# A change to a kernel

A Trainium2 kernel in raw Bass. Each change is traced through the code before it is run; then its result is given, and at the end why.

## The inputs

From the reference program:

~~~python
kernel_name = 'mk_gnn_resnorm_d4_gnn_r64_0a89d3'
~~~

The reference program's inputs, by name, type and shape:

~~~text
x: float32 [100000, 48]
src: int32 [25000]
dst: int32 [25000]
edge_attr_40: float32 [25000, 40]
edge_attr_48: float32 [25000, 48]
edge_weight: float32 [25000]
node_type_119: int32 [100000]
node_vec: float32 [100000]
L0_gnn_eps: float32 [1]
L1_gnn_W: float32 [48, 48]
L1_gnn_b: float32 [48]
L2_gnn_W: float32 [48, 48]
L2_gnn_b: float32 [48]
L3_gnn_W1: float32 [48, 40]
L3_gnn_b1: float32 [48]
L3_gnn_W2: float32 [48, 48]
L3_gnn_b2: float32 [48]
L3_gnn_emb: float32 [119, 32]
L3_gnn_adaptW: float32 [32, 32]
L3_gnn_gamma: float32 [48]
L3_gnn_beta: float32 [48]
~~~

## The kernel

This version passes the check below. Parts that the changes do not touch are left out, as marked.

~~~python
from contextlib import ExitStack, contextmanager
import concourse.bass as bass
from concourse import mybir
P = 128
D = 48
N = 100000
CN = 784
NP = P * CN
E = 25000
CE = 196
EP = P * CE
R = 28
H = 14
NBLK = CE // R
# ... lines 15 to 22 left out
Z = 120
# ... lines 24 to 43 left out
    def __init__(self, sem, step=1):
        self.sem, self.step, self.n, self.turn = sem, step, 0, 0
    def add(self):
        self.n += self.step
        return self.step
    def up(self, times=1):
        self.n += self.step * times
        return self.now()
# ... lines 52 to 66 left out
        before = {c: c.n for c in per}
# ... lines 68 to 75 left out
def bass_gnn(nc, A, OUT):
    ALU, ACT, X = mybir.AluOpType, mybir.ActivationFunctionType, mybir.AxisListType.X
    ctx = ExitStack()
    with ctx:
# ... lines 80 to 101 left out
        MG = sb("MG", [P, 1 + CE, D])
        M = MG[:, 1:1 + CE, :]
        XD = sb("XD", [P, CE, XW])
        XS = XD[:, :, 0:D]
# ... lines 106 to 110 left out
        du = sb("du", [P, 2, R, D])
        sq = sb("sq", [P, 2, R, D])
# ... lines 113 to 115 left out
        hT = sb("hT", [98, 2, 512])
        w1c = sb("w1c", [98, 96])
        mu = sb("mu", [P, 2, R])
        var = sb("var", [P, 2, R])
        std = sb("std", [P, 2, R])
# ... lines 121 to 128 left out
        pre = sb("pre", [P, CE])
# ... lines 130 to 145 left out
        w1b = sb("w1b", [97, 96])
        w2b = sb("w2b", [97, 96])
# ... lines 148 to 153 left out
        rows = sb("rows", [P, 3, D])
# ... lines 155 to 160 left out
        rbc = sb("rbc", [P, D])
# ... lines 162 to 166 left out
        su = sub[:, :, :].rearrange("p h w -> p (h w)")[:, 0:R * D].rearrange("p (c d) -> p c d", d=D)
# ... lines 168 to 202 left out
        ring4 = ring[:, :, :, :].rearrange("p h c w -> p (h c w)")[:, 0:4 * H * D].rearrange(
# ... lines 204 to 206 left out
        PS = ctx.enter_context(nc.psum_tensor("PS", [P, 8 * 512], F32))
        psT0, psT1, psA, psB, psC, psO0, psG, psS = (PS[:, k * 512:(k + 1) * 512] for k in range(8))
        psT = [psT0, psT1]
        psO = [psO0, psA, psB, psC, psS]
        muP = psG[:, 384:384 + 2 * R].rearrange("p (h c) -> p h c", h=2)
        srsP = psG[:, 440:440 + 2 * R].rearrange("p (h c) -> p h c", h=2)
        t0P = psS[:, 0:CE]
# ... lines 214 to 219 left out
        ROWS = tuple(f"rows{c}" for c in range(CE // H))
        S = {n: sem(n) for n in (
            "dve", "act", "pool",
            "look", "flag", "g_ld", "g_ask", "g_turned", "g_dve", "g_pool", "g_sorted", "g_places", "g_fill",
            "g_rows", "g_trans", "g_copied", "g_ea", "g_st", "g_free",
            "consts", "edges", "ea48", "init", "spread", "returned", "pool_turns", "pe_turns",
            "hot", "lane_ready", "lane_hot", "counted", "deg_done", "col_ready", "xa_ld0", "xa_ld1", "xa_done",
# ... lines 227 to 245 left out
        def _(sp):
# ... lines 247 to 259 left out
            for at, of in ((0, 0), (D + 1, D)):
                sp.dma_start(w1c[at:at + D, :], A["w1b"][of:of + D, :]).then_inc(consts.sem, consts.add())
            sp.dma_start(w1c[2 * D + 1:2 * D + 2, :], A["w1b"][2 * D:2 * D + 1, :]).then_inc(consts.sem, consts.add())
            for j, name in enumerate(("b2", "gamma", "beta")):
                sp.dma_start(rows[:, j, :], A[name].broadcast_to([P, D])).then_inc(consts.sem, consts.add())
            sp.dma_start(c2e[:, :], A["eps"].broadcast_to([P, 1])).then_inc(consts.sem, consts.add())
# ... lines 266 to 293 left out
            def load_edges(src, dst, weight, ea):
# ... lines 295 to 299 left out
                sp.dma_start(M, ea.rearrange("(p c) d -> p c d", p=P)).then_inc(ea48.sem, ea48.add())
# ... lines 301 to 402 left out
        def _(pool):
# ... lines 404 to 417 left out
            rows, xs_free = views(*ROWS), views("xs_free")[0]
            def gather_in_place(table, w, of, free=None):
                for c in range(CE // H):
                    if free:
                        pool.wait_ge(free.sem, free.up())
                    for t in range(c * H, c * H + H):
                        pool.indirect_dma_start(
                            XD[:, t, 0:w], None, table, bass.IndirectOffsetOnAxis(ap=of[:, t:t + 1], axis=0)
                                ).then_inc(rows[c].sem, rows[c].add())
# ... lines 427 to 432 left out
            def ring_used(h):
                pool.wait_ge(ring_read.sem, ring_read.up())
# ... lines 435 to 450 left out
            def scatter(table, rows_of=stage, halved=False):
                for c in range(CE // H):
                    h = c % 2
                    pool.wait_ge(rows_ready.sem, rows_ready.up())
                    for t in range(H):
                        if halved and c == 0 and t == H // 2:
                            pool.wait_ge(rows_ready.sem, rows_ready.up())
                        pool.indirect_dma_start(
                            table, bass.IndirectOffsetOnAxis(ap=put[:, c * H + t:c * H + t + 1], axis=0),
# ... lines 460 to 464 left out
            def sort_edges():
                g_own, g_fill, g_free = views("g_pool", "g_fill", "g_free")
                pool.wait_ge(S["g_places"], 1)
                with loop(pool, CE // H, {g_own: 1, g_fill: H, g_free: 1}) as c:
                    nc.gpsimd.tensor_copy(idx[:, 0, :], srcI[:, bass.ds(c * H, H)]).then_inc(g_own.sem, g_own.add())
                    pool.wait_ge(g_own.sem, g_own.now())
                    pool.sem_inc(S["pool_turns"], 1)
                    for t in range(H):
                        pool.indirect_dma_start(
                            ring[:, 0, t, 0:EW], None, A["erec"],
                            bass.IndirectOffsetOnAxis(ap=idx[:, 0, t:t + 1], axis=0)).then_inc(g_fill.sem, g_fill.add())
# ... lines 476 to 491 left out
            ring_read.n = CE // H
            pool.wait_ge(short_done.sem, short_done.up())
            scatter(X2)
            for h in range(2):
                pool.wait_ge(rec_st[h].sem, rec_st[h].up(NBLK))
# ... lines 497 to 500 left out
            pool.wait_ge(S["h2_st"], 16 * NBLK)
# ... lines 502 to 506 left out
        def _(act):
# ... lines 508 to 510 left out
            centered, var_ready, rows_new, scanned = views("centered", "var_ready", "rows_new", "scanned")
# ... lines 512 to 520 left out
            def before(c, h, to=maskT):
                nc.scalar.activation(terms[:, h, :, 0:1],
                                     MG[:, bass.ds(c * H, 1), :].rearrange("p c d -> p d c"), ACT.Copy
                                     ).then_inc(spread.sem, spread.add())
                nc.scalar.activation(to[:, :, 1:H + 1],
                                     cont[:, bass.ds(c * H, H)].unsqueeze(1).broadcast_to([P, D, H]),
                                     ACT.Copy).then_inc(spread.sem, spread.add())
            def give_back(c, h):
                act.wait_ge(scanned.sem, scanned.up())
                nc.scalar.activation(M[:, bass.ds(c * H, H), :],
                                     sums[:, h, :, 1:H + 1].rearrange("p d c -> p c d"), ACT.Copy
                                     ).then_inc(returned.sem, returned.add())
                act.wait_ge(returned.sem, returned.now())
            def squares(units):
                for h, u in units:
                    act.wait_ge(centered.sem, centered.up())
                    nc.scalar.activation(sq[:, h, :, :], u, ACT.Square).then_inc(S["squared"], 1)
            def roots(units, scale=1.0 / D):
                for h, u in units:
                    act.wait_ge(var_ready.sem, var_ready.up())
                    nc.scalar.activation(std[:, h, :], var[:, h, :], ACT.Sqrt, bias=lneps[:, 0:1],
                                         scale=scale).then_inc(S["std_ready"], 1)
            def norm(units, scale=1.0 / D):
                squares(units)
                roots(units, scale)
            def evacuate(groups=range(4), tall=96):
                for g in groups:
                    w = 256 if g == 3 else 512
                    act.wait_ge(trans.sem, trans.up())
                    nc.scalar.activation(hT[0:tall, g % 2, 0:w], psT[g % 2][0:tall, 0:w], ACT.Copy
                                         ).then_inc(S["hT_ready"], 1)
            def to_stage(of, i, halves=(0, 1)):
                if 0 in halves:
                    act.wait_ge(rows_new.sem, rows_new.up())
                for h in halves:
                    stage_free(h)
                    nc.scalar.activation(stage[:, h, :, :], of[:, bass.ds((2 * i + h) * H, H), :], ACT.Copy
# ... lines 558 to 561 left out
            pair = [(0, du[:, 0, :, :]), (1, du[:, 1, :, :])]
            xld = views("xa_ld0", "xa_ld1")
            def degrees(k):
                for h in range(2):
                    act.wait_ge(xld[h].sem, xld[h].up())
                    rows_of, cols = din[:, h, :].rearrange("p (c w) -> p c w", w=XW), bass.ds((k + h) * R, R)
                    nc.scalar.activation(rows_of[:, :, D + 2], cum[:, cols], ACT.Copy).then_inc(own.sem, own.add())
                    nc.scalar.activation(rows_of[:, :, D + 3], deg[:, cols], ACT.Copy).then_inc(own.sem, own.add())
# ... lines 570 to 590 left out
            for _ in range(DBLK // 2):
                norm(pair, c2s[:, 0:1])
            def to_stage1(c):
                if c % 2 == 0:
                    act.wait_ge(rows_new.sem, rows_new.up())
                h, cols = c % 2, bass.ds(c * H, H)
                stage_free(h)
                nc.scalar.activation(stage1[:, h, :, 0:D], XS[:, cols, :], ACT.Copy).then_inc(own.sem, own.add())
                nc.scalar.activation(stage1[:, h, :, D], XD[:, cols, D + 3], ACT.Copy).then_inc(own.sem, own.add())
                act.wait_ge(own.sem, own.now())
                act.sem_inc(S["rows_ready"], 1)
            for i in range(0, NBLK, 2):
                norm([(0, su[:, :, :])] + pair[1:] if i + 1 < NBLK else [(0, su[:, :, :])])
# ... lines 604 to 606 left out
            def short1(n):
# ... lines 608 to 610 left out
                evacuate(tall=97)
# ... lines 612 to 619 left out
            evacuate(tall=97)
# ... lines 621 to 644 left out
            def update():
                evacuate()
                norm(pair[:1])
            evacuate()
            for h, (a, b) in enumerate(FIRST):
                act.wait_ge(centered.sem, centered.up())
                nc.scalar.activation(sq[:, 0, a:b, :], du[:, 0, a:b, :], ACT.Square).then_inc(S["squared"], 1)
                act.wait_ge(var_ready.sem, var_ready.up())
                nc.scalar.activation(std[:, 0, a:b], var[:, 0, a:b], ACT.Sqrt, bias=lneps[:, 0:1], scale=1.0 / D
                                     ).then_inc(S["std_ready"], 1)
                act.wait_ge(rows_new.sem, rows_new.up())
                stage_free(h)
                nc.scalar.activation(stage[:, h, :, :], XS[:, h * H:(h + 1) * H, :], ACT.Copy).then_inc(S["rows_ready"], 1)
            for i in range(1, 4):
                update()
                to_stage(XS, i)
            update()
            update()
            to_stage(XS, 4)
            update()
            to_stage(XS, 5)
            to_stage(XS, 6, (0,))
# ... lines 667 to 669 left out
            for c in range(CE // H):
                h, cols = c % 2, slice(c * H, (c + 1) * H)
# ... lines 672 to 675 left out
                nc.scalar.activation(ring[:, h, :, D:RW], GX[:, cols, :], ACT.Copy).then_inc(own.sem, own.add())
                nc.scalar.activation(ring[:, h, :, 0:D], M[:, cols, :], ACT.Copy).then_inc(own.sem, own.add())
                act.wait_ge(own.sem, own.now())
                act.dma_start(recv[:, cols, :], ring[:, h, :, :]).then_inc(rec_st[h].sem, rec_st[h].add())
            to_stage(XS, 6, (1,))
            fill[0].n = fill[1].n = CE // 2 * 16
            rb_ld, h2_ready = views("rb_ld0", "rb_ld1"), views("h2_ready")[0]
            rb_st, (ring_read, h2_st) = views("rb_st0", "rb_st1"), views("ring_read", "h2_st")
            by_src = RECB.rearrange("(p c) w -> p c w", p=P)
            def dense_pair():
                squares(pair)
                for h in range(2):
                    act.wait_ge(var_ready.sem, var_ready.up())
                    nc.scalar.activation(std[:, h, :], var[:, h, :], ACT.Sqrt, bias=lneps[:, 0:1], scale=1.0 / D
                                         ).then_inc(own.sem, own.add())
                    nc.scalar.activation(std2[:, h, :], var[:, h, :], ACT.Sqrt, bias=eps2[:, 0:1],
                                         scale=(1.0 + EPS) / D).then_inc(own.sem, own.add())
                    act.wait_ge(own.sem, own.now())
                    act.sem_inc(S["std_ready"], 1)
                norm(pair)
            def records(c, h):
                cols = bass.ds(c * H, H)
                act.wait_ge(fill[h].sem, fill[h].up(H))
                act.dma_start(by_src[:, cols, :], ring[:, h, :, :]).then_inc(rb_st[h].sem, rb_st[h].add())
                nc.scalar.activation(nv[:, cols], ring[:, h, :, 2 * D], ACT.Copy).then_inc(own.sem, own.add())
                nc.scalar.activation(put4[:, cols], ring[:, h, :, PLACE], ACT.Copy).then_inc(own.sem, own.add())
                act.wait_ge(own.sem, own.now())
                act.sem_inc(S["ring_free"], 1)
                before(c, h)
                give_back(c, h)
            record_turn = {own: 4, scanned: 2, spread: 4, returned: 2, fill[0]: H, fill[1]: H, rb_st[0]: 1, rb_st[1]: 1}
            act.wait_ge(S["by_src"], 1)
            for i in range(REC_PAIRS):
                for h in range(2):
                    records(2 * i + h, h)
                dense_pair()
            for i in range(NBLK - REC_PAIRS):
                for h in range(2):
# ... lines 714 to 720 stand in the diff
                act.dma_start(back[:, h, :, :], by_src[:, bass.ds(c * H, H), :]).then_inc(rb_ld[h].sem, rb_ld[h].add())
            h2_rows = H2.rearrange("(p c) d -> p c d", p=P)
            for h in range(2):
                act.wait_ge(rb_st[h].sem, rb_st[h].now())
                load_back(h, h)
            for h in range(4):
                refill(h)
                act.sem_inc(S["h2_free"], 1)
            for i in range(NBLK):
                evacuate()
                cols = bass.ds(i * R, R)
                act.wait_ge(h2_ready.sem, h2_ready.up())
                act.dma_start(h2_rows[:, cols, :], M[:, cols, :]).then_inc(h2_st.sem, h2_st.add())
            for i in range(NBLK):
                norm(pair[:1])
                if i in SRC_PAIRS:
                    dense_pair()
            act.wait_ge(h2_st.sem, h2_st.now())
# ... lines 739 to 749 stand in the diff
                                     scale=1.0 / D).then_inc(S["std_ready"], 1)
                give_back(c, h)
                if not last:
                    load_back(c + 2, h)
            term_turn = {own: 2, scanned: 2, spread: 4, returned: 2, centered: 2, var_ready: 2, ring_read: 2,
                         rb_ld[0]: 1, rb_ld[1]: 1}
            for i in range(LAST_PAIRS):
                for h in range(2):
                    terms_of(2 * i + h, h)
                dense_pair()
            for i in range(NBLK - 1 - LAST_PAIRS):
# ... lines 761 to 764 left out
            for at, n in PIECES:
                for _ in range(2):
                    act.wait_ge(centered.sem, centered.up())
                    nc.scalar.activation(sq[:, 0, 0:n, :], halfP[:, 0:n, :], ACT.Square).then_inc(S["squared"], 1)
                    act.wait_ge(var_ready.sem, var_ready.up())
                    nc.scalar.activation(std[:, 0, 0:n], var[:, 0, 0:n], ACT.Sqrt, bias=lneps[:, 0:1], scale=1.0 / D
                                         ).then_inc(S["std_ready"], 1)
# ... lines 772 to 775 left out
                nc.scalar.activation(stage[:, h, off:off + n, :], XS[:, at:at + n, :], ACT.Copy
                                     ).then_inc(S["rows_ready"], 1)
        @block.tensor
        def _(pe):
            T = nc.tensor
            hot, ask, h_ready, hT_ready, mm_used = views("hot", "ask_pe", "h_ready", "hT_ready", "mm_used")
            ld = views("ld0", "ld1")
            pe.wait_ge(S["consts"], 16 * 25)
            pe.wait_ge(S["init"], 1)
            def flip():
                pe.wait_ge(ask.sem, ask.up())
                T.transpose(psG[0:D + 1, 0:P], tail[:, :], ident[:, :]).then_inc(S["pe_done"], 1)
# ... lines 788 to 800 stand in the diff
                    last.then_inc(S["trans"], 1)
                turn(0)
                turn(1)
                for k in range(4 * len(blocks)):
                    g = k % 4
                    pe.wait_ge(hT_ready.sem, hT_ready.up())
# ... lines 807 to 816 stand in the diff
                        if parts and k == 0:
                            pe.wait_ge(h_ready.sem, h_ready.up())
                        turn(k + 2)
            def sort_edges():
                g_ask, g_rows, g_copied = views("g_ask", "g_rows", "g_copied")
                for n in sort_turns()[0]:
                    pe.wait_ge(g_ask.sem, g_ask.up())
                    for h in range(2):
                        last = T.transpose(psT[0][:, h * P:(h + 1) * P], (vb, va)[n][:, h * P:(h + 1) * P], ident[:, :])
                    last.then_inc(S["g_turned"], 1)
                with loop(pe, CE // H, {g_rows: 1, g_copied: H}) as c:
                    pe.wait_ge(g_rows.sem, g_rows.up())
                    pe.sem_inc(S["pe_turns"], 1)
                    for t in range(H):
                        pe.wait_ge(g_copied.sem, g_copied.up())
                        pe.sem_inc(S["pe_turns"], 1)
                        T.transpose(psT[0][0:A_DIM, 0:P], ring[:, 0, t, D:D + A_DIM], ident[:, :]
# ... lines 834 to 839 left out
            T.matmul(psG[0:G, 0:Z], adT, embT, start=True, stop=True).then_inc(S["pe_done"], 1)
            pe.wait_ge(ask.sem, ask.up())
            T.matmul(psG[0:Z, 0:Z], embT, aez, start=True, stop=True).then_inc(S["pe_done"], 1)
# ... lines 843 to 846 left out
            def count_edges(g, start, stop):
# ... lines 848 to 850 left out
                for c in range(2):
                    last = T.matmul((psA, psB)[c][:, 0:CN // 2], ohp[:, lane_hot.n % 2, g, :],
                                    ohc[:, g, c * (CN // 2):(c + 1) * (CN // 2)],
                                    start=start, stop=stop, skip_group_check=True)
                last.then_inc(S["counted"], 1)
# ... lines 856 to 864 left out
            for n in sort_turns()[0]:
                pe.wait_ge(ask.sem, ask.up())
                for h in range(2):
                    last = T.transpose(psT[0][:, h * P:(h + 1) * P], (vb, va)[n][:, h * P:(h + 1) * P], ident[:, :])
                last.then_inc(S["pe_done"], 1)
            pe.wait_ge(ask.sem, ask.up())
            for a in range(2):
                last = T.transpose(psT[0][0:CE // 2, a * P:(a + 1) * P], zs[:, a * (CE // 2):(a + 1) * (CE // 2)], ident[:, :])
            last.then_inc(S["pe_done"], 1)
# ... lines 874 to 877 left out
            for i in range(NBLK):
                for _ in range(PER // 2):
                    product([(din[:, h, :], h) for h in range(2)], w1c, YW)
            hots, ma, mused = views("hots", "mlp_a", "mlp_used")
            mld = views("mlp_ld0", "mlp_ld1", "mlp_ld2")
            def hidden(k):
                pe.wait_ge(mld[k % 3].sem, mld[k % 3].up(2))
                pe.sem_inc(S["pe_turns"], 1)
                T.matmul(psA[0:2 * D, :], wm1[:, :], eaT[k % 3], start=True, stop=True).then_inc(S["mlp_t"], 1)
            def factors(k):
# ... lines 888 to 890 left out
                for c in range(min(8, CE - 8 * k)):
                    bank = ((psB, psC), (psO[0], psS))[k % 2][c // 4]
                    last = T.matmul(bank[:, c % 4 * Z:(c % 4 + 1) * Z], zT[:, k % 2, c * P:(c + 1) * P], logit[:, :],
                                    start=True, stop=True)
                last.then_inc(S["mlp_o"], 1)
                pe.wait_ge(ma.sem, ma.up())
                for j in range(4):
                    last = T.matmul((psG, psT[1])[k % 2][:, j * 2 * D:(j + 1) * 2 * D],
                                    h1T[:, k % 2, j * P:(j + 1) * P], wm2[:, :], start=True, stop=True)
                last.then_inc(S["mlp_g"], 1)
                if k + 1 < GROUPS:
                    hidden(k + 1)
            hidden(0)
            for k in range(GROUPS):
                factors(k)
# ... lines 906 to 922 stand in the diff
            flip_back(0)
        @block.vector
        def _(dve):
            V = nc.vector
            own, = views("dve")
            def one(instruction):
                instruction.then_inc(own.sem, own.add())
                dve.wait_ge(own.sem, own.now())
            def along(t, w=D):
                return t.unsqueeze(2).broadcast_to([P, t.shape[1], w])
            def down(t, n=R):
                return t.unsqueeze(1).broadcast_to([P, n, t.shape[1]])
            act_done, pe_done = views("act_done", "pe_done")
            ld, st, rows_in = views("ld0", "ld1"), views("st0", "st1"), views(*ROWS)
            squared, std_ready, mm, counted = views("squared", "std_ready", "mm", "counted")
            mm_used, spread, returned, scanned = views("mm_used", "spread", "returned", "scanned")
# ... lines 939 to 945 left out
            V.memset(hT[:, :, :], 1.0).then_inc(own.sem, own.add())
# ... lines 947 to 958 left out
            one(V.tensor_reduce(zcol[:, :], t1[:, 0:Z], X, ALU.add))
            one(V.tensor_scalar(rows[:, 0, :], rows[:, 0, :], 0.0, None, ALU.max))
            one(V.tensor_reduce(mu[:, 0, 0:1], rows[:, 0, :], X, ALU.add))
            one(V.scalar_tensor_tensor(rbc[:, :], mu[:, 0, 0:1].broadcast_to([P, D]), -1.0 / D, rows[:, 0, :],
                                       ALU.mult, ALU.add))
            dve.sem_inc(S["init"], 1)
            dve.sem_inc(mm_used.sem, mm_used.up(2))
# ... lines 966 to 970 left out
            one(V.tensor_reduce(carry[:, 0:1], end[:, :], X, ALU.add))
            one(V.tensor_copy(tail[:, :], carry[:, 0:1].broadcast_to([P, D + 1])))
            ask_pe()
            one(V.tensor_reduce(carry[0:1, 1:2], psG[0:1, 0:P], X, ALU.add))
# ... lines 975 to 977 left out
            def sort(own, ask, answered, pos):
                def one(instruction):
                    instruction.then_inc(own.sem, own.add())
                    dve.wait_ge(own.sem, own.now())
# ... lines 982 to 1015 left out
                for m in range(1, 16):
# ... lines 1017 to 1030 left out
                    elif m == 8:
# ... lines 1032 to 1074 left out
            def flipped(to, column):
                one(V.tensor_copy(tail[:, :], column.broadcast_to([P, D + 1])))
                ask_pe()
                one(V.tensor_copy(to[:, :], psG[0:D + 1, 0:P]))
            def order(key, after, before):
# ... lines 1080 to 1083 left out
                one(V.tensor_scalar(pre[:, :], key, key[:, 0:1], cont[:, 0:1], ALU.is_equal, ALU.mult))
                one(V.tensor_scalar(suf[:, :], key, key[:, CE - 1:CE], carry[:, 0:1], ALU.is_equal, ALU.mult))
                flipped(fullT, pre[:, CE - 1:CE])
# ... lines 1087 to 1112 left out
            for i in range(CE // R):
                for t in range(R):
                    g = t % 4
                    dve.wait_ge(counted.sem, counted.up())
                    V.tensor_scalar(ohc[:, g, :], iota[:, :], colf[:, bass.ds(i * R + t, 1)], None, ALU.is_equal
# ... lines 1118 to 1123 left out
            one(V.tensor_copy(tail[:, :], cum[:, CN - 1:CN].broadcast_to([P, D + 1])))
# ... lines 1125 to 1135 left out
            one(V.reciprocal(deg, deg))
# ... lines 1137 to 1141 left out
            def scan(h, by):
                part = slice(h * D * (H + 1), (h + 1) * D * (H + 1))
                return V.tensor_tensor_scan(sums_row[:, part], by[:, :, :].rearrange("p d c -> p (d c)"),
                                            terms_row[:, part], 0.0, ALU.mult, ALU.add)
            def summed(h, parts=3, by=maskT):
                dve.wait_ge(spread.sem, spread.up(parts))
# ... lines 1148 to 1159 left out
            for i in range(2 * NBLK):
                dve.wait_ge(rows_in[i].sem, rows_in[i].up(H))
                cols = bass.ds(i * H, H)
                V.tensor_tensor(terms[:, 0, :, 1:H + 1].rearrange("p d c -> p c d"), M[:, cols, :], XS[:, cols, :],
                                ALU.add
                                ).then_inc(own.sem, own.add())
                V.tensor_copy(maskC[:, :, 1:H + 1], cont[:, cols].unsqueeze(1).broadcast_to([P, D, H])
                              ).then_inc(own.sem, own.add())
                V.tensor_copy(zs[:, cols], XD[:, cols, D + 1].bitcast(I32)).then_inc(own.sem, own.add())
                one(V.tensor_copy(terms[:, 0, :, 0:1], MG[:, bass.ds(i * H, 1), :].rearrange("p c d -> p d c")))
# ... lines 1170 to 1172 left out
                one(V.tensor_copy(M[:, cols, :], sums[:, 0, :, 1:H + 1].rearrange("p d c -> p c d")))
# ... lines 1174 to 1182 left out
            def carries(with_counts, last=M[:, CE - 1, :]):
# ... lines 1184 to 1186 left out
                V.tensor_copy(tail[:, 0:D], last).then_inc(own.sem, own.add())
# ... lines 1188 to 1196 left out
            def carried(cols, mask=pre, n=R, work=su):
                one(V.tensor_tensor(work[:, :, :], along(mask[:, cols]), down(shift), ALU.mult))
                one(V.tensor_tensor(M[:, cols, :], M[:, cols, :], work[:, :, :], ALU.add))
            mean, inverse, shift = muP, srsP, carryP
            def norm(units, factor=None, free=False, stores=False, keep=None):
                for h, x, u, out in units:
                    V.tensor_reduce(mean[:, h, :], x, X, ALU.add).then_inc(own.sem, own.add())
                dve.wait_ge(own.sem, own.now())
                for h, x, u, out in units:
                    V.scalar_tensor_tensor(u, along(mean[:, h, :]), -1.0 / D, x, ALU.mult, ALU.add
                                           ).then_inc(S["centered"], 1)
                for h, x, u, out in units:
                    dve.wait_ge(squared.sem, squared.up())
                    if free:
                        dve.sem_inc(S["in_free"], 1)
                    V.tensor_reduce(var[:, h, :], sq[:, h, :, :], X, ALU.add).then_inc(S["var_ready"], 1)
                for h, x, u, out in units:
                    dve.wait_ge(std_ready.sem, std_ready.up())
                    V.reciprocal(inverse[:, h, :], std[:, h, :]).then_inc(own.sem, own.add())
                    if keep:
                        V.tensor_copy(keep(h), var[:, h, :]).then_inc(own.sem, own.add())
                dve.wait_ge(own.sem, own.now())
                for h, x, u, out in units:
                    if stores:
                        dve.wait_ge(st[h].sem, st[h].now())
                    if factor is None:
                        V.tensor_tensor(out, u, along(inverse[:, h, :]), ALU.mult).then_inc(own.sem, own.add())
                    else:
                        V.scalar_tensor_tensor(out, u, factor, along(inverse[:, h, :]), ALU.mult, ALU.mult
                                               ).then_inc(own.sem, own.add())
                dve.wait_ge(own.sem, own.now())
            NORM1, NORM2 = 3, 6
            DU = [du[:, h, :, :] for h in range(2)]
            DO = [do[:, h, :, :] for h in range(2)]
            pair = [(h, DU[h], DU[h], DO[h]) for h in range(2)]
            def wide(h, w):
                return din[:, h, 0:R * w].rearrange("p (c w) -> p c w", w=w)[:, :, 0:D]
# ... lines 1234 to 1240 left out
            for i in range(NBLK):
                for q in range(PER // 2):
                    for h in range(2):
                        dve.wait_ge(ld[h].sem, ld[h].up())
                    norm([(h, wide(h, XW), DU[h], do1[:, h, :, 0:D]) for h in range(2)], factor=c2e[:, 0:1], free=True,
                         stores=True)
                    for h in range(2):
                        V.tensor_copy(do1[:, h, :, D], deg[:, bass.ds((PER * i + 2 * q + h) * R, R)]
# ... lines 1249 to 1253 left out
            for i in range(0, NBLK, 2):
                units = []
                for h in range(min(2, NBLK - i)):
                    cols, work = bass.ds((i + h) * R, R), (su, DU[1])[h]
                    carried(cols, work=work)
                    for c in (2 * (i + h), 2 * (i + h) + 1):
                        dve.wait_ge(rows_in[c].sem, rows_in[c].up(H))
                    one(V.scalar_tensor_tensor(work[:, :, :], XS[:, cols, :], c2e[:, 0:1], M[:, cols, :],
                                               ALU.mult, ALU.add))
                    units.append((h, work[:, :, :], work[:, :, :], XS[:, cols, :]))
                norm(units)
                dve.sem_inc(S["rows_new"], len(units))
            def taken(h, x):
                for g in range(4):
                    n = 4 if g == 3 else 8
                    dve.wait_ge(mm.sem, mm.up())
                    V.scalar_tensor_tensor(DU[h][:, 8 * g:8 * g + n, :],
                                           psO[(4 * h + g) % 5][:, 0:n * D].rearrange("p (c d) -> p c d", d=D), 0.0,
                                           x(g, n), ALU.max, ALU.add).then_inc(mm_used.sem, mm_used.add())
            ring_read, = views("ring_read")
            def messages(h):
                dve.wait_ge(fill[h].sem, fill[h].up(H))
                V.tensor_tensor(terms[:, h, :, 1:H + 1].rearrange("p d c -> p c d"), ring[:, h, :, 0:D],
                                along(ring[:, h, :, D]), ALU.mult).then_inc(ring_read.sem, ring_read.add())
                dve.wait_ge(ring_read.sem, ring_read.now())
# ... lines 1279 to 1281 left out
            for i in range(NBLK):
                for q in range(PER // 2):
                    for h in range(2):
                        dve.wait_ge(ld[h].sem, ld[h].up())
                        taken(h, lambda g, n: wide(h, YW)[:, 8 * g:8 * g + n, :])
                        dve.wait_ge(mm_used.sem, mm_used.now())
                        dve.sem_inc(S["in_free"], 1)
                    norm(pair, stores=True)
# ... lines 1290 to 1299 left out
            V.memset(hT[96:98, :, :], 1.0).then_inc(own.sem, own.add())
# ... lines 1301 to 1308 left out
            one(V.reciprocal(t0[:, :], t0[:, :]))
# ... lines 1310 to 1320 left out
            def factors(k):
# ... lines 1322 to 1327 left out
                for c in range(n):
                    bank = ((psB, psC), (psO[0], psS))[k % 2][c // 4]
# ... lines 1330 to 1335 left out
                for a in range(n // 4):
                    V.tensor_tensor(gsum[:, a, :, :], gate[:, a, :, :], along(lg[:, 4 * a:4 * a + 4]), ALU.add
# ... lines 1338 to 1340 left out
                cols = slice(8 * k, 8 * k + n)
                one(V.tensor_tensor(GX[:, cols, 0:D], gsum[:, 0:n // 4, :, :].rearrange("p a c d -> p (a c) d"),
                                    along(t1[:, cols]), ALU.mult))
# ... lines 1344 to 1350 left out
            one(V.tensor_copy(t0P, t0[:, :]))
            messages(MESSAGES[GROUPS] % 2)
            dve.wait_ge(returned.sem, returned.now() + 2 * NBLK - 1)
            carries(False, sums[:, 1, :, H])
            dve.sem_inc(S["srt_ready"], 1)
            for a, b in FIRST:
                part = su[:, a:b, :]
                one(V.tensor_tensor(part, along(pre[:, a:b]), down(shift, b - a), ALU.mult))
                one(V.tensor_tensor(part, M[:, a:b, :], part, ALU.add))
                one(V.tensor_tensor(part, part, along(t0P[:, a:b]), ALU.mult))
                dve.sem_inc(S["h_ready"], 1)
            for n, (a, b) in enumerate(FIRST):
                for g in (2 * n, 2 * n + 1):
                    cols = slice(8 * g, min(8 * g + 8, R))
                    dve.wait_ge(mm.sem, mm.up())
                    V.scalar_tensor_tensor(DU[0][:, cols, :],
                                           psO[g][:, 0:(cols.stop - cols.start) * D].rearrange("p (c d) -> p c d", d=D),
                                           0.0, XS[:, cols, :], ALU.max, ALU.add).then_inc(mm_used.sem, mm_used.add())
                dve.wait_ge(mm_used.sem, mm_used.now())
                u = du[:, 0, a:b, :]
                one(V.tensor_reduce(mean[:, 0, a:b], u, X, ALU.add))
                V.scalar_tensor_tensor(u, along(mean[:, 0, a:b]), -1.0 / D, u, ALU.mult, ALU.add
                                       ).then_inc(S["centered"], 1)
                dve.wait_ge(squared.sem, squared.up())
                V.tensor_reduce(var[:, 0, a:b], sq[:, 0, a:b, :], X, ALU.add).then_inc(S["var_ready"], 1)
                dve.wait_ge(std_ready.sem, std_ready.up())
                one(V.reciprocal(inverse[:, 0, a:b], std[:, 0, a:b]))
                one(V.tensor_tensor(XS[:, a:b, :], u, along(inverse[:, 0, a:b]), ALU.mult))
                dve.sem_inc(S["rows_new"], 1)
            dve.wait_ge(returned.sem, returned.up(2 * NBLK))
            for i in range(1, NBLK):
                cols = bass.ds(i * R, R)
                carried(cols)
                one(V.tensor_tensor(su[:, :, :], M[:, cols, :], along(t0P[:, cols]), ALU.mult))
                dve.sem_inc(S["h_ready"], 1)
                taken(0, lambda g, n: XS[:, bass.ds(i * R + 8 * g, n), :])
                dve.wait_ge(mm_used.sem, mm_used.now())
                norm([(0, DU[0], DU[0], XS[:, cols, :])])
                dve.sem_inc(S["rows_new"], 1)
            one(V.tensor_tensor(M, XS[:, :, :], along(end[:, :]), ALU.mult))
            one(V.tensor_scalar(t0[:, :], end[:, :], -1.0, 1.0, ALU.mult, ALU.add))
            for f in range(D):
                V.tensor_tensor_scan(M[:, ::-1, f], t0[:, ::-1], M[:, ::-1, f], 0.0, ALU.mult, ALU.add
# ... lines 1394 to 1396 left out
            one(V.tensor_copy(tail[:, 0:D], M[:, 0, :]))
# ... lines 1398 to 1402 left out
            for i in range(NBLK):
                carried(bass.ds(i * R, R), suf)
# ... lines 1405 to 1425 left out
            V.tensor_copy(rbcP, rbc[:, :]).then_inc(own.sem, own.add())
            V.tensor_copy(gammaP, rows[:, 1, :]).then_inc(own.sem, own.add())
            one(V.tensor_copy(betaP, rows[:, 2, :]))
            dve.sem_inc(S["by_src"], 1)
            def dense_pair():
                for h in range(2):
                    dve.wait_ge(ld[h].sem, ld[h].up())
                    V.tensor_tensor(DU[h], wide(h, D), down(rbcP), ALU.add).then_inc(S["centered"], 1)
                for h in range(2):
                    dve.wait_ge(squared.sem, squared.up())
                    dve.sem_inc(S["in_free"], 1)
                    V.tensor_reduce(var[:, h, :], sq[:, h, :, :], X, ALU.add).then_inc(S["var_ready"], 1)
                for h in range(2):
                    dve.wait_ge(std_ready.sem, std_ready.up())
                    V.reciprocal(srsP[:, h, :], std[:, h, :]).then_inc(own.sem, own.add())
                    V.reciprocal(sr2[:, h, :], std2[:, h, :]).then_inc(own.sem, own.add())
                dve.wait_ge(own.sem, own.now())
                for h in range(2):
                    V.tensor_tensor(DU[h], DU[h], along(srsP[:, h, :]), ALU.mult).then_inc(own.sem, own.add())
                    one(V.tensor_tensor(sr2[:, h, :], sr2[:, h, :], std[:, h, :], ALU.mult))
                for h in range(2):
                    V.tensor_tensor(factorP[:, h, :, :], along(sr2[:, h, :]), down(gammaP), ALU.mult
                                    ).then_inc(own.sem, own.add())
                dve.wait_ge(own.sem, own.now())
                for h in range(2):
                    V.scalar_tensor_tensor(DU[h], factorP[:, h, :, :], 1.0, DU[h], ALU.add, ALU.mult).then_inc(own.sem, own.add())
                dve.wait_ge(own.sem, own.now())
                for h in range(2):
                    V.tensor_tensor(DU[h], DU[h], down(betaP), ALU.add).then_inc(own.sem, own.add())
                dve.wait_ge(own.sem, own.now())
                norm(pair, stores=True)
# ... lines 1457 to 1459 left out
            def records(h):
                dve.wait_ge(fill[h].sem, fill[h].up(H))
                V.tensor_tensor(terms[:, h, :, 1:H + 1].rearrange("p d c -> p c d"), ring[:, h, :, 0:D],
                                along(ring[:, h, :, DIS]), ALU.mult).then_inc(S["ring_read"], 1)
                dve.wait_ge(S["ring_read"], ring_read.up())
                summed(h, 2)
            pair_turn = {ld[0]: 1, ld[1]: 1, st[0]: 1, st[1]: 1, squared: 4, std_ready: 4}
            PAIR = 4 + 4 + 2 + 2 + 2 + NORM2
            record_turn = {fill[0]: H, fill[1]: H, spread: 4, ring_read: 2}
            for i in range(REC_PAIRS):
                for h in range(2):
                    records(h)
                dense_pair()
            for i in range(NBLK - REC_PAIRS):
                for h in range(2):
                    records(h)
            dve.wait_ge(returned.sem, returned.up(2 * NBLK))
            carries(True)
# ... lines 1478 to 1495 stand in the diff
            one(V.tensor_copy(tail[:, D:D + 1], cnt[:, CE - 1:CE]))
            ask_pe()
            one(V.tensor_copy(tailT[:, :], psG[0:D + 1, 0:P]))
            one(V.tensor_tensor_scan(shT[:, 1:P + 1], fullT[:, :], tailT[:, :], 0.0, ALU.mult, ALU.add))
            ask_pe()
            one(V.tensor_copy(carry[:, :], psG[:, P:P + D + 1]))
            one(V.scalar_tensor_tensor(cnt[:, :], pre[:, :], carry[:, D:D + 1], cnt[:, :], ALU.mult, ALU.add))
            one(V.tensor_scalar(t0[:, :], cnt[:, :], 1e-8, None, ALU.max))
            one(V.reciprocal(t0[:, :], t0[:, :]))
            one(V.tensor_tensor(pre[:, :], pre[:, :], t0[:, :], ALU.mult))
            for i in range(NBLK):
# ... lines 1507 to 1514 stand in the diff
            rb_ld, filled = views("rb_ld0", "rb_ld1"), views("h2_fill0", "h2_fill1", "h2_fill2", "h2_fill3")
            def terms_of(c, h):
                u, o, q = du[:, h, 0:H, :], do[:, h, 0:H, :], sq[:, h, 0:H, :]
# ... lines 1518 to 1527 stand in the diff
                dve.wait_ge(std_ready.sem, std_ready.up())
                one(V.reciprocal(srsP[:, h, 0:H], std[:, h, 0:H]))
                one(V.tensor_tensor(terms[:, h, :, 1:H + 1].rearrange("p d c -> p c d"), u, along(srsP[:, h, 0:H]),
                                    ALU.mult))
                summed(h, 2)
            term_turn = {own: 8, fill[0]: H, fill[1]: H, spread: 4, ring_read: 2, squared: 2, std_ready: 2,
                         rb_ld[0]: 1, rb_ld[1]: 1}
            for i in range(LAST_PAIRS):
                for h in range(2):
                    terms_of(2 * i + h, h)
                dense_pair()
            for i in range(NBLK - LAST_PAIRS):
                if i == NBLK - LAST_PAIRS - 1:
                    one(V.tensor_tensor(M[:, 0:H, :], M[:, 0:H, :], along(t0[:, 0:H]), ALU.mult))
                    one(V.tensor_tensor(M[:, 0:H, :], M[:, 0:H, :], XS[:, 0:H, :], ALU.add))
# ... lines 1543 to 1545 left out
            def norm_half(out, half):
                H = half.shape[1]
                one(V.tensor_reduce(mu[:, 0, 0:H], half, X, ALU.add))
                V.scalar_tensor_tensor(half, along(mu[:, 0, 0:H]), -1.0 / D, half, ALU.mult, ALU.add
                                       ).then_inc(S["centered"], 1)
                dve.wait_ge(squared.sem, squared.up())
                V.tensor_reduce(var[:, 0, 0:H], sq[:, 0, 0:H, :], X, ALU.add).then_inc(S["var_ready"], 1)
                dve.wait_ge(std_ready.sem, std_ready.up())
                one(V.reciprocal(srs[:, 0, 0:H], std[:, 0, 0:H]))
                one(V.tensor_tensor(out, half, along(srs[:, 0, 0:H]), ALU.mult))
            for at, n in PIECES:
                cols, half = slice(at, at + n), halfP[:, 0:n, :]
                one(V.tensor_tensor(half, along(pre[:, cols]), down(carry[:, 0:D], n), ALU.mult))
                if at < H:
                    one(V.tensor_tensor(half, M[:, cols, :], half, ALU.add))
                else:
                    if at == H:
                        dve.wait_ge(returned.sem, returned.up(2 * NBLK))
                    one(V.tensor_tensor(M[:, cols, :], M[:, cols, :], along(t0[:, cols]), ALU.mult))
                    one(V.tensor_tensor(half, M[:, cols, :], half, ALU.add))
                    one(V.tensor_tensor(half, half, XS[:, cols, :], ALU.add))
                norm_half(half, half)
                one(V.tensor_tensor(half, half, down(rows[:, 1, :], n), ALU.mult))
                one(V.tensor_tensor(half, half, down(rows[:, 2, :], n), ALU.add))
                one(V.tensor_tensor(half, half, XS[:, cols, :], ALU.add))
                norm_half(XS[:, cols, :], half)
                dve.sem_inc(S["rows_new"], 1)
def kernel(**inputs):
# ... lines 1574 to 1579 left out
    def padded(a, rows, width):
        out = np.zeros((rows, width), a.dtype)
# ... lines 1582 to 1585 left out
    def twice(w, b):
        out = np.zeros((97, 96), f32)
        out[0:D, 0:D] = w.T
        out[D:96, D:96] = w.T
# ... lines 1590 to 1608 left out
    arrays = {
# ... lines 1610 to 1618 left out
        "w1b": twice(f["L1_gnn_W"], f["L1_gnn_b"]), "w2b": twice(f["L2_gnn_W"], f["L2_gnn_b"]),
        "wm1": np.ascontiguousarray(f["L3_gnn_W1"].T), "bm1": f["L3_gnn_b1"][:, None],
        "wm2": np.concatenate([f["L3_gnn_W2"].T, f["L3_gnn_b2"][None]]),
        "embT": np.ascontiguousarray(padded(f["L3_gnn_emb"], Z, G).T),
        "adT": np.ascontiguousarray(f["L3_gnn_adaptW"].T),
# ... lines 1624 to 1634 left out
~~~

## The check

Each version is built for the chip and then run in the instruction-level simulator with its race detector on. The run must end, and the outputs must be finite and agree with the reference within bounds. A version can fail by a data race, a semaphore race, a deadlock, NaN or inf, wrong values, a read of memory that it has not written, or a refusal by the build. The simulator fills memory that was never written with NaN and refuses most reads of bytes that still belong to an earlier tile.

## Change 1, to the kernel above

~~~diff
--- before.py
+++ after.py
@@ -714,7 +714,7 @@
                     records(2 * (i + REC_PAIRS) + h, h)
             function(t0[:, :])
             def refill(h):
-                nc.scalar.activation(ring4[:, h, :, :], rows[:, 0, :].unsqueeze(1).broadcast_to([P, H, D]), ACT.Copy
+                nc.scalar.activation(ring4[:, h, :, :], rbc[:, :].unsqueeze(1).broadcast_to([P, H, D]), ACT.Copy
                                      ).then_inc(own.sem, own.add())
                 act.wait_ge(own.sem, own.now())
             def load_back(c, h):
@@ -739,11 +739,10 @@
             ring_read.n = 2 * CE // H
             def terms_of(c, h, last=False):
                 act.wait_ge(ring_read.sem, ring_read.up())
+                nc.scalar.activation(sq[:, h, 0:H, :], du[:, h, 0:H, :], ACT.Square).then_inc(S["squared"], 1)
                 if c + 4 < CE // H:
                     refill(c % 4)
                     act.sem_inc(S["h2_free"], 1)
-                act.wait_ge(centered.sem, centered.up())
-                nc.scalar.activation(sq[:, h, 0:H, :], du[:, h, 0:H, :], ACT.Square).then_inc(S["squared"], 1)
                 before(c, h)
                 act.wait_ge(var_ready.sem, var_ready.up())
                 nc.scalar.activation(std[:, h, 0:H], var[:, h, 0:H], ACT.Sqrt, bias=lneps[:, 0:1],
@@ -788,13 +787,15 @@
             def flip_back(at):
                 pe.wait_ge(ask.sem, ask.up())
                 T.transpose(psG[:, P:P + D + 1], shT[:, at:at + P], ident[0:D + 1, 0:D + 1]).then_inc(S["pe_done"], 1)
-            def product(blocks, weights, w=D, parts=False):
+            def product(blocks, weights, w=D, parts=False, banks=5):
                 tall = D + w
                 def turn(k):
                     rows_of, h = blocks[k // 4]
                     g = k % 4
                     if g == 0 and h is not None:
                         pe.wait_ge(ld[h].sem, ld[h].up())
+                    elif g == 0 and not parts:
+                        pe.wait_ge(h_ready.sem, h_ready.up())
                     for j in range(2 if g == 3 else 4):
                         at = 2 * (4 * g + j) * w
                         last = T.transpose(psT[g % 2][0:tall, j * P:(j + 1) * P], rows_of[:, at:at + tall], ident[:, :])
@@ -807,10 +808,10 @@
                     used = mm_used.up()
                     if k < 2:
                         pe.wait_ge(mm_used.sem, used)
-                    elif k >= 5:
-                        pe.wait_ge(mm_used.sem, used - 3)
+                    elif k >= banks:
+                        pe.wait_ge(mm_used.sem, used - (banks - 2))
                     for j in range(2 if g == 3 else 4):
-                        last = T.matmul(psO[k % 5][:, j * 96:(j + 1) * 96], hT[0:tall + 1, g % 2, j * P:(j + 1) * P],
+                        last = T.matmul(psO[k % banks][:, j * 96:(j + 1) * 96], hT[0:tall + 1, g % 2, j * P:(j + 1) * P],
                                         weights[:, :], start=True, stop=True)
                     last.then_inc(S["mm"], 1)
                     if k + 2 < 4 * len(blocks):
@@ -906,17 +907,17 @@
             flip()
             flip_back(0)
             su_rows = su[:, :, :].rearrange("p c d -> p (c d)")
-            def products(weights, parts=False):
-                for i in range(NBLK):
-                    pe.wait_ge(h_ready.sem, h_ready.up())
-                    product([(su_rows, None)], weights, D, parts and i == 0)
-            products(w1b, True)
+            pe.wait_ge(h_ready.sem, h_ready.up())
+            product([(su_rows, None)], w1b, D, True)
+            for i in range(1, NBLK):
+                product([(su_rows, None)], w1b)
             flip()
             flip_back(1)
             flip()
             flip()
             flip_back(0)
-            products(w2b)
+            du_rows = du[:, 1, :, :].rearrange("p c d -> p (c d)")
+            product([((su_rows, du_rows)[i % 2], None) for i in range(NBLK)], w2b, banks=4)
             flip()
             flip_back(0)
             flip()
@@ -1478,18 +1479,26 @@
             one(V.tensor_copy(t0[:, :], cnt[:, :]))
             ask_act()
             one(V.reciprocal(t0P, t0[:, :]))
+            def mean_of(i):
+                cols, work = slice(i * R, (i + 1) * R), (su, DU[1])[i % 2]
+                one(V.tensor_tensor(work, along(pre[:, cols]), down(shift), ALU.mult))
+                one(V.tensor_tensor(work, M[:, cols, :], work, ALU.add))
+                one(V.tensor_tensor(work, work, along(t0P[:, cols]), ALU.mult))
+                dve.sem_inc(S["h_ready"], 1)
+            mean_of(0)
             for i in range(NBLK):
-                cols = bass.ds(i * R, R)
-                carried(cols)
-                one(V.tensor_tensor(su[:, :, :], M[:, cols, :], along(t0P[:, cols]), ALU.mult))
-                dve.sem_inc(S["h_ready"], 1)
+                cols = slice(i * R, (i + 1) * R)
+                if i + 1 < NBLK:
+                    mean_of(i + 1)
                 for g in range(4):
                     n = 4 if g == 3 else 8
                     dve.wait_ge(mm.sem, mm.up())
-                    V.tensor_scalar(M[:, bass.ds(i * R + 8 * g, n), :],
-                                    psO[g][:, 0:n * D].rearrange("p (c d) -> p c d", d=D), 0.0, None, ALU.max
-                                    ).then_inc(mm_used.sem, mm_used.add())
+                    V.tensor_scalar(M[:, i * R + 8 * g:i * R + 8 * g + n, :],
+                                    psO[(4 * i + g) % 4][:, 0:n * D].rearrange("p (c d) -> p c d", d=D), 0.0, None,
+                                    ALU.max).then_inc(mm_used.sem, mm_used.add())
                 dve.wait_ge(mm_used.sem, mm_used.now())
+                one(V.tensor_reduce(mean[:, 0, :], M[:, cols, :], X, ALU.add))
+                one(V.scalar_tensor_tensor(M[:, cols, :], along(mean[:, 0, :]), -1.0 / D, M[:, cols, :], ALU.mult, ALU.add))
                 dve.sem_inc(S["h2_ready"], 1)
             counts(nv[:, :])
             V.memset(shT[:, 0:1], 0.0).then_inc(own.sem, own.add())
@@ -1507,8 +1516,12 @@
                 cols = bass.ds(i * R, R)
                 for c in (2 * i, 2 * i + 1):
                     dve.wait_ge(rows_in[c].sem, rows_in[c].up(H))
-                one(V.tensor_tensor(DU[0], XS[:, cols, :], M[:, cols, :], ALU.add))
-                norm([(0, DU[0], DU[0], XS[:, cols, :])])
+                V.tensor_tensor(DU[0], XS[:, cols, :], M[:, cols, :], ALU.add).then_inc(S["centered"], 1)
+                dve.wait_ge(squared.sem, squared.up())
+                V.tensor_reduce(var[:, 0, :], sq[:, 0, :, :], X, ALU.add).then_inc(S["var_ready"], 1)
+                dve.wait_ge(std_ready.sem, std_ready.up())
+                one(V.reciprocal(inverse[:, 0, :], std[:, 0, :]))
+                one(V.tensor_tensor(XS[:, cols, :], DU[0], along(inverse[:, 0, :]), ALU.mult))
                 if i in SRC_PAIRS:
                     dense_pair()
             one(V.memset(maskT[:, :, 0:1], 0.0))
@@ -1518,10 +1531,6 @@
                 dve.wait_ge(rb_ld[h].sem, rb_ld[h].up())
                 dve.wait_ge(filled[c % 4].sem, filled[c % 4].up(H))
                 V.tensor_tensor(u, ring4[:, c % 4, :, :], back[:, h, :, 0:D], ALU.add).then_inc(S["ring_read"], 1)
-                dve.wait_ge(S["ring_read"], ring_read.up())
-                one(V.tensor_reduce(muP[:, h, 0:H], u, X, ALU.add))
-                V.scalar_tensor_tensor(u, along(muP[:, h, 0:H]), -1.0 / D, u, ALU.mult, ALU.add
-                                       ).then_inc(S["centered"], 1)
                 dve.wait_ge(squared.sem, squared.up())
                 V.tensor_reduce(var[:, h, 0:H], q, X, ALU.add).then_inc(S["var_ready"], 1)
                 one(V.tensor_tensor(u, u, back[:, h, :, D:2 * D], ALU.mult))
~~~

### Trace

1. The diff, hunk by hunk.
- ACT `refill`: the source of `ring4` becomes `rbc` instead of `rows[:, 0, :]`.
- ACT `terms_of`: the wait on `centered` goes, and the Square of `du` into `sq` moves directly behind the wait on `ring_read`.
- PE `product`: a `banks` argument, a wait on `h_ready` inside `turn`, and new modulus and `mm_used` distance.
- PE phases: the first layer splits into one `parts` product plus six others. The second becomes one 28-turn product over `su`/`du[:, 1]` with `banks=4`.
- DVE second layer: `mean_of` with two work buffers, and `M` centred before `h2_ready`.
- DVE edge norm: written out without a mean reduction.
- DVE `terms_of`: the `ring_read` wait, mean and centring go.

2. `refill`. Who writes `rbc`? `one(V.scalar_tensor_tensor(rbc[:, :], mu..., -1.0 / D, rows[:, 0, :], ...))` runs before `init`, and ACT has since waited on `by_src`, which DVE raises after reading `rbc` into `rbcP`. The bytes are written and ordered. `rbc` is [P, D], so `unsqueeze(1).broadcast_to([P, H, D])` has the old shape. Its value is relu(b2) minus its mean.

3. Is a sum without a mean subtraction still centred? In `terms_of`, `u` is `ring4` plus `back[..., 0:D]`. `ring4` holds `rbc` or a gathered H2 row. H2 is stored from `M` after `V.scalar_tensor_tensor(M[:, cols, :], along(mean), -1.0 / D, M, ...)`, so it is centred, and replacement or addition both stay centred. The record's first D columns come from `M` in `ring[:, h, :, 0:D]`, which was built from `XS` times `end`, scanned with 0/1 coefficients. `XS` was the output of a norm without gamma or beta. Those rows have zero mean apart from rounding. The passing `dense_pair` also centres only the bias for the same table. `squared`, `var` and scale 1/D then give the same variance. In the edge loop `XS` (a gathered, normed row) plus the centred `M` follows the same algebra. Values close, as far as the printed lines reach.

4. ACT/DVE `terms_of`, c = 0. ACT sets `ring_read.n = 28` and waits for 29. DVE made 14 increments in messages and 14 in records, and the tensor_tensor that writes `u` makes the 29th on completion. ACT squares `u` and raises `squared`; DVE waits on it before reducing `q`. Is DVE's later `u * back` a read-after-write without a wait, given the Trainium skill's warning that the DRAIN after every DVE op does not protect it? The removed wait is replaced by a chain: `u` complete, `ring_read`, ACT Square complete, `squared`, DVE. That also covers the in-place overwrite of `u` against ACT's read. Closed.

5. Refill of slot c % 4 follows ACT's `ring_read` wait, so DVE has read the slot. For c = 13 no refill occurs. `load_back(c + 2, h)` still follows `give_back`, which waits for the scan and hence for `u * back`. `sq[:, h]` for c + 2 is rewritten after ACT's `var_ready` wait for c. `var` is rewritten only after `std_ready`. Closed.

6. Counters. `centered` loses its increment in DVE `terms_of` and its wait in ACT `terms_of`, so the later waits over PIECES still match. In the edge loop each trip gives one `centered`, one `var_ready`, one `squared`, one `std_ready`, matching `norm(pair[:1])`. `term_turn` still says `own: 8, ring_read: 2` although the function now adds less. Does something compare it? The printed loops around `terms_of` are plain `for`; only `with loop(...)` takes such a dictionary, and lines 761-764 and 1543-1545 are left out. The latter begin inside a plain `for`. No printed line consumes it.

7. PE first layer. For i = 0 with `parts=True`, the outer wait takes the first `h_ready` and `k == 0` takes the second, as before. For i = 1..6, `turn(0)` takes one each. With `banks=5` the distance is `used - 3` and k never reaches 5. Unchanged.

8. PE second layer banks. DVE seeds `mm_used` with 2, so a wait for `used` at global matmul m means m - 2 evacuated. k = 0 waits for that; k = 1 waits for everything before this product. So k = 2, 3 find banks `psB`, `psC` empty. k = 4 writes `psO0` after `used - 2`, that is m - 4 evacuated, the previous user of that bank. k = 27 is the same against k = 23. DVE reads `psO[(4 * i + g) % 4]`, the same index as `k % 4`. `psS` is never written, so `t0P` survives.

9. `psT` and `hT`. `turn(k + 2)` writes `psT[k % 2]` after `hT_ready` for k. ACT refills `hT[:, k % 2]` after `trans` for k + 2, which sits behind matmul k; the Trainium skill states that matmuls start and complete in program order. Parity holds over block borders since 4 is even.

10. Is there a cycle? DVE does `mean_of(0)`, then `mean_of(1)`, then waits for `mm`. PE at k = 2 needs the second `h_ready` for `turn(4)`: given by `mean_of(1)`. ACT evacuates g = 0..3, then waits for `h2_ready`; PE issues matmul 3 and `turn(5)` without ACT, then waits at k = 4. DVE gets four `mm`, writes `M`, raises `h2_ready`; ACT starts the store and evacuates k = 4. Middle trip, i = 3: `mean_of(4)` runs before `mm` of block 3, and PE needs it at k = 14. Last trip, i = 6: no `mean_of`, and k = 26, 27 call no turn. No cycle.

11. Work buffers. `mean_of(2)` rewrites `su` in trip i = 1, after trip 0 consumed all four `mm` of block 0, so its transposes are complete. `mean_of(3)` rewrites `DU[1]` after block 1's `mm`. The first use of `DU[1]` follows dense work whose ACT reads DVE waited for. Each `mean_of` uses `one`, so writes land before `h_ready`.

12. `M`. `mean_of(i + 1)` reads block i + 1 while the H2 DMA may read blocks up to i - 1. DVE writes block i only after `mean_of(i)` read it and before `h2_ready`. The reduction follows the `mm_used` wait. ACT waits for all `h2_st` before `give_back` writes `M`. Closed.

13. PSUM operands. `mean` is in `psG`, with one PSUM input per instruction: `shift` with `pre`, `t0P` with `work`, `mean` with `M`. PE now runs while DVE reads `shift`. The definition of `carryP` is left out. The old loop kept it across writes of columns 0-383 of psO0/psA/psB/psC and of all of psT except high partitions, which does not settle its bank. If it lay in a product bank, a collision could follow; nothing printed shows that. `psG` and `psS` are untouched by PE in this phase.

14. Weighing. No printed line yields a fault. The riskiest access is PE's reuse of a product bank at k >= 4, closed by `pe.wait_ge(mm_used.sem, used - (banks - 2))`; next is the rewrite of `su` by `mean_of(2)`, closed by the four `mm` waits. Remaining doubt lies in the unprinted `carryP` placement and in the zero-mean claim through omitted lines. The forecast is a pass.

Verdict before the run: it passes the check (chance of passing: 85 in 100).

### Result

The version passed the check.

## Why change 1 passed

A near version failed with a data race:

~~~text
PsumBankConflict: PSUM bank conflict (core 0): DVE READ(PS) and the earlier PE WRITE(PS) both use PSUM bank 7, partitions 0-31, and nothing orders them: the earlier instruction is PE instruction #1779 and engine DVE is only synchronized with PE instructions through #1771.
Prior Instruction I-9783 :  PE Matmult out=[dt.float32@PS_set+3872:[[4096, 128], [1, 96]]] in=[dt.float32@w2b_set:[[96, 97], [1, 96]], dt.float32@hT_set+384:[[1024, 97], [1, 128]]] start_tensor_calc=True stop_tensor_calc=True tile_size=(128, 128) tile_position=(0, 0)  update:S[mm]++1
[cut]
~~~

From that version to this one:

~~~diff
--- before.py
+++ after.py
@@ -788,5 +788,5 @@
                 pe.wait_ge(ask.sem, ask.up())
                 T.transpose(psG[:, P:P + D + 1], shT[:, at:at + P], ident[0:D + 1, 0:D + 1]).then_inc(S["pe_done"], 1)
-            def product(blocks, weights, w=D, parts=False):
+            def product(blocks, weights, w=D, parts=False, banks=5):
                 tall = D + w
                 def turn(k):
@@ -809,8 +809,8 @@
                     if k < 2:
                         pe.wait_ge(mm_used.sem, used)
-                    elif k >= 5:
-                        pe.wait_ge(mm_used.sem, used - 3)
+                    elif k >= banks:
+                        pe.wait_ge(mm_used.sem, used - (banks - 2))
                     for j in range(2 if g == 3 else 4):
-                        last = T.matmul(psO[k % 5][:, j * 96:(j + 1) * 96], hT[0:tall + 1, g % 2, j * P:(j + 1) * P],
+                        last = T.matmul(psO[k % banks][:, j * 96:(j + 1) * 96], hT[0:tall + 1, g % 2, j * P:(j + 1) * P],
                                         weights[:, :], start=True, stop=True)
                     last.then_inc(S["mm"], 1)
@@ -918,5 +918,5 @@
             flip_back(0)
             du_rows = du[:, 1, :, :].rearrange("p c d -> p (c d)")
-            product([((su_rows, du_rows)[i % 2], None) for i in range(NBLK)], w2b)
+            product([((su_rows, du_rows)[i % 2], None) for i in range(NBLK)], w2b, banks=4)
             flip()
             flip_back(0)
@@ -1495,5 +1495,5 @@
                     dve.wait_ge(mm.sem, mm.up())
                     V.tensor_scalar(M[:, i * R + 8 * g:i * R + 8 * g + n, :],
-                                    psO[(4 * i + g) % 5][:, 0:n * D].rearrange("p (c d) -> p c d", d=D), 0.0, None,
+                                    psO[(4 * i + g) % 4][:, 0:n * D].rearrange("p (c d) -> p c d", d=D), 0.0, None,
                                     ALU.max).then_inc(mm_used.sem, mm_used.add())
                 dve.wait_ge(mm_used.sem, mm_used.now())
~~~

The easiest place to break is the bank choice of the joined second-layer product. It now has 28 turns, and PE may run into block i + 1 while DVE is still in `mean_of(i + 2)`, which reads `along(t0P[:, cols])`. `t0P` is `psS[:, 0:CE]`, bank 7, and `psO[4]` is that same `psS`.

With `banks=4` and the reader's `psO[(4 * i + g) % 4]`, only `psO0`, `psA`, `psB` and `psC` are used. Each is rewritten only after `used - (banks - 2)`, which means the matmul four turns back has been evacuated.

The near version used `k % 5`. Its message gives a matmul into PS+3872 = 7*512 + 288, which is `psS` with j = 3, against a DVE read of bank 7. The pair is likely k = 4 and the `t0P` read of `mean_of(2)`. DVE had then waited only for the four `mm` of block 0. After the last matmul of k = 3 come four transposes of `turn(5)` and four matmuls, and 1771 + 8 = 1779. Nothing made PE wait for that DVE read. The matmuls also cover columns 0 to 383, so they would overwrite `t0P` (not run to values).

The old loop made one product per block with k at most 3, so `psO[4]` was never reached there. The rule comes from the message and the PSUM skill page: two engines on one bank and quadrant need an order.

On a chip. No chip run of this version is shown, and a pass in the simulator leaves that open.

The trace in hindsight. The forecast was right. Step 8 decided it: DVE's index matches PE's, the reuse distance is right, and "`psS` is never written, so `t0P` survives". It noted the survival of the values but not the bank conflict with DVE reads that the near version met.

Step 10 has one loose phrase: "PE issues matmul 3 and `turn(5)` without ACT". It holds only as "without further work from ACT": matmul 3 waits for the fourth `hT_ready`, which ACT gives by evacuating g = 3, before it waits for `h2_ready`. The absence of a cycle holds.

Step 13 left the bank of `carryP` open, its definition being left out. The pass settles that no conflict or bad value arises there in the simulator. Steps 3 and 6 also rested partly on left-out lines. The run supports the zero-mean argument and shows that the unchanged `term_turn` did no harm.

To carry over. When per-block products are joined so that the matmuls run ahead of VectorE, list every PSUM bank the longer turn count now reaches and check each against values VectorE still reads there, such as `t0P` in `psS`.
